# A change to a kernel

A Trainium2 kernel in raw Bass. Each change is traced through the code before it is run; then its result is given, and at the end why.

## The inputs

From the reference program:

~~~python
kernel_name = 'mk_hybrid_d1_jaxref_r4_8c7cec'
~~~

The reference program's inputs, by name, type and shape:

~~~text
L0_attn_a_x: float32 [4, 1024, 256]
L0_attn_a_Wd_q_w: float32 [256, 128]
L0_attn_a_Wd_q_b: float32 [128]
L0_attn_a_Wu_q_w: float32 [128, 256]
L0_attn_a_Wu_q_b: float32 [256]
L0_attn_a_Wq_r_w: float32 [128, 256]
L0_attn_a_Wq_r_b: float32 [256]
L0_attn_a_Wk_r_w: float32 [256, 256]
L0_attn_a_Wk_r_b: float32 [256]
L0_attn_a_Wd_kv_w: float32 [256, 128]
L0_attn_a_Wd_kv_b: float32 [128]
L0_attn_a_Wu_k_w: float32 [128, 256]
L0_attn_a_Wu_k_b: float32 [256]
L0_attn_a_Wu_v_w: float32 [128, 256]
L0_attn_a_Wu_v_b: float32 [256]
L0_attn_a_Wo_w: float32 [256, 256]
L0_attn_a_Wo_b: float32 [256]
L0_attn_b_W_x: float32 [256, 256]
L0_attn_b_W_z: float32 [256, 256]
L0_attn_b_W_params: float32 [96, 256]
L0_attn_b_conv_w: float32 [256, 1, 4]
L0_attn_b_W_dt: float32 [256, 64]
L0_attn_b_b_dt: float32 [256]
L0_attn_b_A_log: float32 [256, 16]
L0_attn_b_D_param: float32 [256]
L0_attn_b_W_out: float32 [256, 256]
L0_ffn_W_fc: float32 [1024, 256]
L0_ffn_W_proj: float32 [256, 1024]
~~~

## The kernel

This version passes the check below. Parts that the changes do not touch are left out, as marked.

~~~python
import numpy as np
from contextlib import ExitStack
import concourse.bass as bass
from concourse import mybir
F32 = mybir.dt.float32
BF16 = mybir.dt.bfloat16
I32 = mybir.dt.int32
ALU = mybir.AluOpType
ACT = mybir.ActivationFunctionType
AX_X = mybir.AxisListType.X
P = 128
B, S, D = 4, 1024, 256
T = B * S
TW = 512
NT = T // TW
TPB = S // TW
DC = D // P
# ... lines 18 to 23 left out
FF = 4 * D
FC = FF // P
BLOCKS = TW // P
R = 64
NS = 16
TAPS = 4
# ... lines 30 to 33 left out
SROWS = len(Q_PARTS) * HD
MROWS = SROWS + 3
# ... lines 36 to 70 left out
class Mem:
# ... lines 72 to 74 left out
    def sb(self, name, shape, dt=F32, side=None):
        return self.ctx.enter_context(self.nc.sbuf_tensor(name, shape, dt, side=side))
    def bank(self, name):
        return self.ctx.enter_context(self.nc.psum_tensor(name, [P, TW], F32))
    def sem(self, name):
        sem = self.ctx.enter_context(self.nc.semaphore(name))
# ... lines 81 to 91 left out
def project(nc, io, x, vT, split_scr, begun):
    SIDES = 2
    with ExitStack() as ctx:
# ... lines 95 to 149 left out
        def _(sp):
            def load_x(t):
                if t >= 2:
                    sp.wait_ge(norm.scaled, BLOCKS * (t - 1))
                sp.dma_start(x[:, BLOCKS * t:BLOCKS * t + BLOCKS], x_dram[t]).then_inc(x_in[t % 2], 16)
# ... lines 155 to 220 left out
        def _(pe):
# ... lines 222 to 226 left out
            def latent(t, u):
# ... lines 228 to 231 left out
                for k in range(DC):
                    mm = nc.tensor.matmul(lat_bank[:], (wdq, wdkv)[u][:, k], xn[:, t % 2, k], start=(k == 0), stop=(k == DC - 1))
                mm.then_inc(proj_ready, 1)
            def rotary(t, side):
                for c in range(DC):
                    cols = slice(c * P, (c + 1) * P)
                    if side == 1:
                        if t:
                            pe.wait_ge(rotated, (t - 1) * SIDES * ROTS + ROTS + 2 * c + 2)
                        for k in range(DC):
                            mm = nc.tensor.matmul(rot_bank[c], wkr[:, k, cols], xn[:, t % 2, k],
                                                  start=(k == 0), stop=(k == DC - 1))
                    else:
                        pe.wait_ge(latent_kept, t * 2 + 2)
                        pe.wait_ge(rotated, t * SIDES * ROTS + 2 * c + 2)
                        mm = nc.tensor.matmul(rot_bank[c], wq[:, 1, cols], ct[:, 0], start=True, stop=True)
                    mm.then_inc(proj_ready, 1)
            def compact(t, side):
                for c in range(DC):
# ... lines 251 to 253 left out
                    mm = nc.tensor.matmul(comp_bank[c], wkc[:, cols] if side == 1 else wq[:, 0, cols], ct[:, side],
                                          start=True, stop=True)
                    mm.then_inc(proj_ready, 1)
            def values(t):
                pe.wait_ge(latent_kept, t * 2 + 1)
                pe.wait_ge(norm.kept, t * DC + DC)
                for pair in range(2):
                    for j in range(2):
                        tok = slice((2 * pair + j) * P, (2 * pair + j + 1) * P)
                        mm = nc.tensor.matmul(tr_bank[pair][:, j * D:(j + 1) * D], ct[:, 1, tok], wv[:], start=True, stop=True)
                    mm.then_inc(proj_ready, 1)
# ... lines 265 to 278 left out
            for c in range(DC):
                mm = nc.tensor.matmul(bias_bank[:, 0:D], bv_wide[:, c], wo[:, c], start=(c == 0), stop=(c == DC - 1))
            mm.then_inc(bias_made, 1)
            pe.wait_ge(stack_in, 2 * STACK_LOAD)
            for n in range(PAIRS):
# ... lines 284 to 290 left out
                for kh in range(2):
                    mm = nc.tensor.matmul(max_banks[n % 2][:, kh], begun["qs0"][0:SROWS, half, j, qt * P:(qt + 1) * P],
                                          begun["ks0"][0:SROWS, j, kh * TW:(kh + 1) * TW], start=True, stop=True)
                mm.then_inc(unit_ready, 1)
# ... lines 295 to 299 left out
        def _(act):
            nc.scalar.preload_act_table_set("natural_log_exp_and_others")
# ... lines 302 to 324 left out
            norm.guess(nc, act, 0)
            norm.scale(nc, act, 0, 0)
            norm.guess(nc, act, 1)
            keep_xn(0)
            act.wait_ge(consts_in, CONSTS)
            for t in range(NT):
# ... lines 331 to 342 left out
                if t + 2 < NT:
                    norm.guess(nc, act, t + 2)
# ... lines 345 to 445 left out
def attend(nc, io, x, vT, split_scr, begun, o_scr, recip_scr, early, done_with):
# ... lines 447 to 452 left out
    with ExitStack() as ctx:
# ... lines 454 to 466 left out
        score_bank = [m.ctx.enter_context(nc.psum_tensor(f"score_bank{i}", [P, 2, TW], F32)) for i in range(2)]
# ... lines 468 to 591 left out
        def _(pe):
# ... lines 593 to 605 left out
            def scores(g, r, s, pair):
                pe.wait_ge(probs_ready, g * 2 * STEPS + 2 * s + pair + 1)
                qh, kt = s // QT, s % QT
                for j in (2 * pair, 2 * pair + 1):
                    mm = nc.tensor.matmul(score_bank[pair][:, j % 2], ks[r][0:MROWS, j, kt * P:(kt + 1) * P],
                                          qs[r][0:MROWS, qh, j, :], start=True, stop=True)
                mm.then_inc(scores_ready, 1)
# ... lines 613 to 640 left out
            def pv(g, r, s):
# ... lines 642 to 648 left out
                for j in range(G):
                    mm = nc.tensor.matmul(o_bank[32 * j:32 * j + 32, :], vg[r][:, kt, j], probs[:, s % 2, j],
                                          start=(kt == 0), stop=(kt == QT - 1))
                mm.then_inc(pv_done, 1)
# ... lines 653 to 711 left out
class TokenNorm:
    def __init__(self, m, x, ident, tag, scaled_x=None):
        self.x, self.ident = x, ident
        self.stats, self.moments = m.sb("stats" + tag, [P, BLOCKS, 6]), m.sb("moments" + tag, [P, BLOCKS, 2])
        self.log_var, self.guess_rs, self.step, self.rs, self.neg_mean = (
            m.sb(n + tag, [P, BLOCKS]) for n in ("log_var", "guess_rs", "step", "rs", "neg_mean"))
        self.eps_col = m.sb("eps_col" + tag, [P, 1])
        self.scaled_x = m.sb("scaled_x" + tag, [P, BLOCKS, D]) if scaled_x is None else scaled_x
# ... lines 720 to 724 left out
    def statistics(self, nc, dve, k, t):
        if k:
            dve.wait_ge(self.guessed, 2 * k)
        for b in range(BLOCKS):
            nc.vector.bn_stats(self.stats[:, b], self.x[:, BLOCKS * t + b]).then_inc(self.counted, 1)
        for b in range(BLOCKS):
            dve.wait_ge(self.counted, BLOCKS * k + b + 1)
            nc.vector.bn_aggr(self.moments[:, b], self.stats[:, b]).then_inc(self.moments_made, 1)
    def guess(self, nc, act, k):
        if k:
            act.wait_ge(self.factors, k)
        else:
            act.wait_ge(self.set, 1)
        act.wait_ge(self.moments_made, BLOCKS * k + BLOCKS)
        nc.scalar.activation(self.log_var[:], self.moments[:, :, 1], ACT.Ln, bias=self.eps_col[:]).then_inc(self.guessed, 1)
        act.wait_ge(self.guessed, 2 * k + 1)
        nc.scalar.activation(self.guess_rs[:], self.log_var[:], ACT.Exp, scale=-0.5).then_inc(self.guessed, 1)
    def finish(self, nc, dve, k):
# ... lines 743 to 749 left out
        if k:
            dve.wait_ge(self.scaled, BLOCKS * k)
# ... lines 752 to 756 left out
    def scale(self, nc, act, k, t):
# ... lines 758 to 760 left out
        for b in range(BLOCKS):
            nc.scalar.activation(self.scaled_x[:, b], self.x[:, BLOCKS * t + b], ACT.Identity, bias=self.neg_mean[:, b:b + 1],
                                 scale=self.rs[:, b:b + 1]).then_inc(self.scaled, 1)
    def turn(self, nc, pe, k, banks):
        for b in range(BLOCKS):
            pe.wait_ge(self.scaled, BLOCKS * k + b + 1)
            for c in range(DC):
                mm = nc.tensor.transpose(banks[c][:, b * P:(b + 1) * P], self.scaled_x[:, b, c * P:(c + 1) * P], self.ident[:])
                if b == BLOCKS - 1:
                    mm.then_inc(self.turned, 1)
# ... lines 771 to 774 left out
def merge_heads(nc, io, x, o_scr, recip_scr, early, xn, ident, more_loads):
    with ExitStack() as ctx:
# ... lines 777 to 786 left out
        more_in, ident_in = m.sem("more_in_mh"), m.sem("ident_in_mh")
# ... lines 788 to 795 left out
        def _(sp):
# ... lines 797 to 807 left out
            for dst, src in more_loads:
                sp.dma_start(dst, src).then_inc(more_in, 16)
            sp.wait_ge(more_in, 16 * len(more_loads))
        @block.tensor
        def _(pe):
# ... lines 813 to 821 left out
            def project(t):
# ... lines 823 to 825 left out
                for b in range(BLOCKS):
                    for k in range(DC):
                        mm = nc.tensor.matmul(out_bank[t % 2][b // 2][:, b % 2 * D:(b % 2 + 1) * D],
                                              o_n[:, t % 2, k, b * P:(b + 1) * P], wo[:, k],
                                              start=(k == 0), stop=(k == DC - 1))
                    if b % 2:
                        mm.then_inc(out_ready, 1)
            spread_tile(0)
            for t in range(NT):
                if t + 1 < NT:
                    spread_tile(t + 1)
                if t == NT - 1:
                    pe.wait_ge(ident_in, 16)
                    norm.turn(nc, pe, 0, turn_bank)
                project(t)
        @block.gpsimd
        def _(pool):
            norm.start_pool(nc)
        @block.scalar
        def _(act):
            norm.guess(nc, act, 0)
            norm.scale(nc, act, 0, 0)
            norm.keep(nc, act, 0, turn_bank, lambda c: xn[:, 0, c])
        @block.vector
        def _(dve):
            def divide(t):
                if t >= LOADED:
                    dve.wait_ge(heads_in[t % LOADED], 16 * DC * (t // LOADED))
                if t >= 2:
                    dve.wait_ge(out_ready, DC * (t - 1))
                for c in range(DC):
                    dve.wait_ge(spread, DC * t + c + 1)
                    nc.vector.tensor_tensor(o_n[:, t % 2, c], o_in[:, t % LOADED, c], spread_bank[c][:], ALU.mult)\
                        .then_inc(divided, 1)
            def add(t):
                for i in range(2):
                    dve.wait_ge(out_ready, 2 * t + i + 1)
                    part = x[:, BLOCKS * t + 2 * i:BLOCKS * t + 2 * i + 2]
                    nc.vector.tensor_tensor(part, out_bank[t % 2][i][:].rearrange("p (j d) -> p j d", d=D), part, ALU.add)\
                        .then_inc(x_new, 1)
            divide(0)
            dve.wait_ge(sums_in, 16)
            split_recips(nc, dve, sums, recip_parts, recip_split)
            for t in range(NT):
                if t + 1 < NT:
                    divide(t + 1)
                if t == 3:
                    dve.wait_ge(x_new, 2)
                    norm.statistics(nc, dve, 0, 0)
                if t == 5:
                    norm.finish(nc, dve, 0)
                add(t)
def feed_weights(m, io, tag):
    wfc, wpr, xn = m.sb("wfc" + tag, [P, DC, FF]), m.sb("wpr" + tag, [P, FC, D]), m.sb("xn" + tag, [P, 2, DC, TW])
    return wfc, wpr, xn, [(wfc[:], io["W_fcT"].rearrange("(c p) f -> p c f", p=P)),
                          (wpr[:], io["W_projT"].rearrange("(f p) d -> p f d", p=P))]
BC = 6
SPLIT = 8
XN = 3
def first_scan_tile(m):
# ... lines 886 to 892 stand in the diff
    begun["bc_in"] = [m.sem(f"bc_in{i}") for i in range(BC)]
    begun["xn_out"], begun["xn_in"] = [m.sem(f"xn_out{i}") for i in range(2)], [m.sem(f"xn_in{i}") for i in range(XN)]
    begun["pads_out"] = m.sem("pads_out")
    return begun
def xn_tile(xn_scr, t):
    return xn_scr[t // TPB, :, :, TAPS - 1 + t % TPB * TW:TAPS - 1 + (t % TPB + 1) * TW]
def load_xn(sp, xn, xn_scr, t, xn_out, xn_in):
    sp.wait_ge(xn_out[t % 2], 16 * (t // 2 + 1))
    if t % TPB:
        sp.wait_ge(xn_out[(t - 1) % 2], 16 * ((t - 1) // 2 + 1))
    sp.dma_start(xn[:, t % XN], xn_scr[t // TPB, :, :, t % TPB * TW:t % TPB * TW + TAPS - 1 + TW]).then_inc(xn_in[t % XN], 16)
def bc_rows(bc_scr, t, n):
    return bc_scr[t].rearrange("(g n) t -> n g t", n=NS)[n].partition_broadcast(P)
def feed_forward(nc, x, tag, given, ident, out=None, xn_first=None, io=None, xn_scan=None, xn_scr=None, more_loads=(), w=None,
                 begun=None, bc_scr=None):
    BANKS = 4
    HALVES = 2
    with ExitStack() as ctx:
        m = Mem(nc, ctx)
        wfc, wpr, xn = given
        relu = m.sb("relu" + tag, [P, 2, TW])
        hid = m.sb("hid" + tag, [P, FC, TW])
        count = m.sb("count" + tag, [P, BLOCKS, D])
        own = TokenNorm(m, x, ident, tag + "o")
        hid_bank = [m.bank(f"hid_bank{i}" + tag) for i in range(BANKS)]
        y_bank = [m.bank(f"y_bank{i}" + tag) for i in range(HALVES)]
        turn_bank = [m.bank(f"turn_bank{c}" + tag) for c in range(DC)]
        hid_ready, relu_ready, hid_kept, y_ready, fired, x_new = (
            m.sem(n + tag) for n in ("hid_ready", "relu_ready", "hid_kept", "y_ready", "fired", "x_new"))
        if out is not None:
            x_out = m.sb("x_out" + tag, [P, BLOCKS, D])
            sent = [m.sem(f"sent{i}" + tag) for i in range(HALVES)]
            out_tiles = out.rearrange("b (i j p) d -> (b i) p j d", j=BLOCKS, p=P)
        if begun is not None:
            (exp_a, decay_set, small_summed, consts_set, taps_set, diag_set, bc_out_done, par_made, par_kept, u_made, u_kept,
             dt_made, split, soft_made, soft_step, one_made, bc_in, xn_out, xn_in, pads_out) = (begun[n] for n in (
                 "exp_a", "decay_set", "small_summed", "consts_set", "taps_set", "diag_set", "bc_out_done", "par_made",
# ... lines 930 to 941 stand in the diff
            return xn_first(c) if xn_first is not None and t == 0 else xn[:, t % 2, c]
        def y_of(b):
            return y_bank[b // 2][:, b % 2 * D:(b % 2 + 1) * D]
        @block.sync
        def _(sp):
            if begun is not None:
                for dst, src in more_loads:
                    sp.dma_start(dst, src).then_inc(more_in, 16)
                sp.wait_ge(consts_set, 1)
                for b in range(B):
                    sp.dma_start(xn_scr[b, :, :, 0:TAPS - 1], pads[:]).then_inc(pads_out, 16)
                sp.wait_ge(pads_out, 16 * B)
                for t in range(NT):
                    if t == NT - 1:
                        sp.wait_ge(par_kept, 1)
                        sp.dma_start(bc_scr[0], begun["par"][R:R + 2 * NS]).then_inc(bc_out_done, 16)
                        sp.wait_ge(bc_out_done, 16)
                        for n in range(BC):
                            sp.dma_start(begun["bc"][:, n], bc_rows(bc_scr, 0, n)).then_inc(bc_in[n], 16)
                    sp.wait_ge(forth.kept, DC * t + DC)
                    sp.dma_start(xn_tile(xn_scr, t), xn_out_sb[:, t % 2]).then_inc(xn_out[t % 2], 16)
                    if t < XN:
                        load_xn(sp, xn_scan, xn_scr, t, xn_out, xn_in)
# ... lines 965 to 972 stand in the diff
                for t in range(NT):
                    for i in range(HALVES):
                        sp.wait_ge(x_new, HALVES * t + i + 1)
                        sp.dma_start(out_tiles[t][:, 2 * i:2 * i + 2], x_out[:, 2 * i:2 * i + 2]).then_inc(sent[i], 16)
                for i in range(HALVES):
                    sp.wait_ge(sent[i], 16 * NT)
        @block.gpsimd
        def _(pool):
            own.start_pool(nc)
            if begun is not None:
                forth.start_pool(nc)
                nc.gpsimd.memset(pads[:], 0.0).then_inc(consts_set, 1)
                nc.gpsimd.memset(begun["ones"][:], 1.0).then_inc(consts_set, 1)
                pool.wait_ge(decay_set, 6)
                pool.wait_ge(more_in, LOADS)
                nc.gpsimd.tensor_tensor(begun["rec_diag"][:], ident[:].unsqueeze(1).to_broadcast([P, DC * NS, P]),
                                        a_rec.rearrange("p f n -> p (f n)").unsqueeze(2).to_broadcast([P, DC * NS, P]),
                                        ALU.mult).then_inc(diag_set, 1)
        @block.tensor
        def _(pe):
            def hidden(t, f):
                if t * FC + f >= BANKS:
                    pe.wait_ge(hid_kept, t * FC + f + 1 - BANKS)
                for c in range(DC):
                    mm = nc.tensor.matmul(hid_bank[f % BANKS][:], wfc[:, c, f * P:(f + 1) * P], xn_of(t, c),
                                          start=(c == 0), stop=(c == DC - 1))
                mm.then_inc(hid_ready, 1)
            def project(t, f, b):
                pe.wait_ge(hid_kept, t * FC + f + 1)
                if t and f == 0:
                    pe.wait_ge(fired, LIF_STEPS * (HALVES * (t - 1) + b // 2 + 1))
# ... lines 1004 to 1009 stand in the diff
                for f in range(FC):
                    hidden(t, f)
                    if f >= 3:
                        for b in (0, 2):
                            project(t, f - 3, b)
                    if f == FC - 2 and t and begun is not None:
                        pe.wait_ge(own.kept, DC * t)
                        forth.turn(nc, pe, t - 1, turn_bank)
                for f in range(FC - 3, FC):
                    for b in (0, 2):
                        project(t, f, b)
                if t + 1 < NT:
                    if t and begun is not None:
                        pe.wait_ge(forth.kept, DC * t)
# ... lines 1024 to 1052 stand in the diff
                    .then_inc(small_summed, 1)
        @block.scalar
        def _(act):
            def keep_forth(t):
                if t >= 2:
                    act.wait_ge(xn_out[t % 2], 16 * (t // 2))
                forth.keep(nc, act, t, turn_bank, lambda c: xn_out_sb[:, t % 2, c])
            for t in range(NT):
                if begun is not None and t == NT - 1:
                    act.wait_ge(more_in, LOADS)
                    nc.scalar.activation(a_den, neg_a, ACT.Exp).then_inc(exp_a, 1)
                for f in range(FC):
                    act.wait_ge(hid_ready, t * FC + f + 1)
                    if t * FC + f >= 2:
                        act.wait_ge(hid_kept, t * FC + f - 1)
                    nc.scalar.activation(relu[:, f % 2], hid_bank[f % BANKS][:], ACT.Relu).then_inc(relu_ready, 1)
                    if begun is not None and t:
                        if f == 3:
                            forth.guess(nc, act, t - 1)
                        if f == 4:
                            forth.scale(nc, act, t - 1, t - 1)
                        if f == FC - 1:
                            keep_forth(t - 1)
                    if t + 1 < NT:
                        if f == 5:
                            own.guess(nc, act, t)
                        if f == 6:
                            own.scale(nc, act, t, t + 1)
                if t + 1 < NT:
                    own.keep(nc, act, t, turn_bank, lambda c: xn[:, (t + 1) % 2, c])
# ... lines 1083 to 1089 stand in the diff
                    nc.scalar.activation(relu_part[:, f], dt_banks[f][:], ACT.Relu, bias=w["b_dt"][:, f:f + 1])\
                        .then_inc(split, 1)
# ... lines 1092 to 1098 stand in the diff
                    act.wait_ge(split, 5 + f)
# ... lines 1100 to 1111 stand in the diff
                seen = (t * HALVES + i) * LIF_STEPS
                n, y = count[:, 2 * i:2 * i + 2], y_bank[i][:].rearrange("p (j d) -> p j d", d=D)
                dve.wait_ge(y_ready, t * BLOCKS + 3 + i)
                nc.vector.tensor_scalar(n, y, THETA[0], None, ALU.is_gt).then_inc(fired, 1)
                for k in range(1, LIF_STEPS):
                    dve.wait_ge(fired, seen + k)
                    nc.vector.scalar_tensor_tensor(n, y, THETA[k], n, ALU.is_gt, ALU.add).then_inc(fired, 1)
                dve.wait_ge(fired, seen + LIF_STEPS)
                part = x[:, BLOCKS * t + 2 * i:BLOCKS * t + 2 * i + 2]
                if out is not None and t:
                    dve.wait_ge(sent[i], 16 * t)
                nc.vector.scalar_tensor_tensor(part if out is None else x_out[:, 2 * i:2 * i + 2], n, 1.0 / LIF_STEPS, part,
                                               ALU.mult, ALU.add).then_inc(x_new, 1)
            def make_taps(tap):
                dve.wait_ge(more_in, LOADS)
                nc.vector.tensor_tensor(w["wtap"][:, tap], w["wtap"][:, tap], w["wx"][:], ALU.mult).then_inc(taps_set, 1)
            def make_weights():
                for c in range(DC):
                    nc.vector.tensor_scalar(begun["d_diag"][:, c], ident[:], w["d_par"][:, c:c + 1], None, ALU.mult)\
                        .then_inc(taps_set, 1)
                dve.wait_ge(exp_a, 1)
                nc.vector.tensor_scalar(a_col, a_den, -1.0, None, ALU.mult).then_inc(decay_set, 1)
                dve.wait_ge(decay_set, 1)
                nc.vector.tensor_scalar(is_small, a_den, 1e-8, None, ALU.is_lt).then_inc(decay_set, 1)
                dve.wait_ge(decay_set, 2)
                nc.vector.tensor_scalar(not_small, is_small, -1.0, 1.0, ALU.mult, ALU.add).then_inc(decay_set, 1)
                dve.wait_ge(decay_set, 3)
                nc.vector.scalar_tensor_tensor(a_den, a_col, 1e-10, not_small, ALU.add, ALU.mult).then_inc(decay_set, 1)
                dve.wait_ge(decay_set, 4)
                nc.vector.tensor_tensor(a_den, a_den, is_small, ALU.add).then_inc(decay_set, 1)
                dve.wait_ge(decay_set, 5)
                nc.vector.reciprocal(a_rec, a_den).then_inc(decay_set, 1)
                nc.vector.tensor_copy(neg_a, is_small).then_inc(decay_set, 1)
                dve.wait_ge(decay_set, 7)
                nc.vector.tensor_reduce(begun["small_any"][:], neg_a.rearrange("p c n -> p (c n)"), AX_X, ALU.add)\
                    .then_inc(decay_set, 1)
            for t in range(NT):
                for f in range(FC):
                    dve.wait_ge(relu_ready, t * FC + f + 1)
                    nc.vector.scalar_tensor_tensor(hid[:, f], hid_bank[f % BANKS][:], 0.0, relu[:, f % 2],
                                                   ALU.max, ALU.mult).then_inc(hid_kept, 1)
                    if begun is not None and t:
                        if f == 2:
                            dve.wait_ge(x_new, HALVES * t)
                            forth.statistics(nc, dve, t - 1, t - 1)
                        if f == 3:
                            forth.finish(nc, dve, t - 1)
                    if t + 1 < NT:
                        if f == 4:
                            own.statistics(nc, dve, t, t + 1)
                        if f == 5:
                            own.finish(nc, dve, t)
                    if begun is not None and t == NT - 1 and f >= FC - TAPS:
                        make_taps(f - (FC - TAPS))
                if begun is not None and t == NT - 1:
# ... lines 1167 to 1169 left out
            if begun is not None:
                dve.wait_ge(x_new, HALVES * NT)
                forth.statistics(nc, dve, NT - 1, NT - 1)
                forth.finish(nc, dve, NT - 1)
                for f in range(DC):
                    bank = dt_banks[f][:]
                    dve.wait_ge(one_made, f + 1)
                    nc.vector.scalar_tensor_tensor(bank, bank, 1.0, e_part[:, f], ALU.subtract, ALU.subtract)\
# ... lines 1178 to 1180 left out
                    nc.vector.tensor_tensor(bank, log_part[:, f], bank, ALU.subtract).then_inc(soft_step, 1)
                    dve.wait_ge(soft_step, 2 * f + 2)
                    nc.vector.tensor_tensor(begun["dt"][:, 0, f], bank, relu_part[:, f], ALU.add).then_inc(soft_made, 1)
                dve.wait_ge(small_summed, 1)
                nc.vector.tensor_copy(begun["small_int"][:], dt_banks[0][0:1, 0:1]).then_inc(decay_set, 1)
def scan_weights(m, io):
    w = {n: m.sb(n + "_s", shape) for n, shape in (
        ("wx", [P, DC, D]), ("wz", [P, DC, D]), ("wout", [P, DC, D]), ("wpar", [P, DC, R + 2 * NS]), ("wdt", [R, D]),
        ("wtap", [P, TAPS, DC, D]), ("b_dt", [P, DC]), ("d_par", [P, DC]), ("ident", [P, P]), ("decay", [P, 6, DC, NS]))}
    loads = [(to, io[n].rearrange("(c p) n -> p c n", p=P)) for to, n in
             ((w["wx"][:], "W_xT"), (w["wz"][:], "W_zT"), (w["wout"][:], "W_outT"), (w["wpar"][:], "W_paramsT"),
              (w["decay"][:, 0], "A_log"))]
    loads += [(w["wdt"][:], io["W_dtT"]), (w["b_dt"][:], io["b_dt"]), (w["d_par"][:], io["D_param"])]
    loads += [(w["wtap"][:, :, c, :], io["conv"].partition_broadcast(P)) for c in range(DC)]
    return w, loads
def scan(nc, io, x, xn, xn_scr, w, begun, bc_scr, next_loads, xn_next):
    RING = 6
    OUTS = 5
# ... lines 1199 to 1202 left out
    with ExitStack() as ctx:
        m = Mem(nc, ctx)
        wz, wout, wtap, wpar, wdt, b_dt = (w[n] for n in ("wz", "wout", "wtap", "wpar", "wdt", "b_dt"))
        a_col, is_small = w["decay"][:, 1], w["decay"][:, 2]
        d_diag, rec_diag, ones, small_int, par, dt, bc = (begun[n] for n in (
            "d_diag", "rec_diag", "ones", "small_int", "par", "dt", "bc"))
        u = [begun["u0"], m.sb("u1", [P, DC, TW])]
        state = m.sb("state", [P, DC, NS])
        e_part, relu_part, log_part = (m.sb(n, [P, DC, TW]) for n in ("e_part", "relu_part", "log_part"))
# ... lines 1212 to 1216 left out
        norm = TokenNorm(m, x, w["ident"], "_nx", e_part[:].rearrange("p c (j d) -> p (c j) d", d=D))
# ... lines 1218 to 1222 left out
        par_made, par_kept, u_made, u_kept, dt_made, split, soft_made, soft_step, one_made = (begun[n] for n in (
            "par_made", "par_kept", "u_made", "u_kept", "dt_made", "split", "soft_made", "soft_step", "one_made"))
        xn_out, xn_in = begun["xn_out"], begun["xn_in"]
# ... lines 1226 to 1232 left out
        def xn_of(t, c, back=0):
            return xn[:, t % XN, c, TAPS - 1 - back:TAPS - 1 - back + TW]
        def x_of(t, i):
            return x[:, BLOCKS * t + 2 * i:BLOCKS * t + 2 * i + 2]
# ... lines 1237 to 1245 left out
        def _(sp):
            def bc_out(t):
                sp.wait_ge(par_kept, t + 1)
                sp.dma_start(bc_scr[t], par[R:R + 2 * NS]).then_inc(bc_out_done, 16)
            for t in range(NT):
                sp.wait_ge(bc_out_done, 16 * (t + 1))
                for n in range(NS):
                    g = t * NS + n
                    if n == 8 and t and t + 2 < NT:
                        sp.wait_ge(z_made, DC * t)
                        load_xn(sp, xn, xn_scr, t + 2, xn_out, xn_in)
                    if n == 12 and t + 1 < NT:
                        bc_out(t + 1)
                    if t == NT - 1 and n == 2:
                        sp.wait_ge(u_made, DC * NT)
                        sp.wait_ge(taps_set, TAPS + DC)
                        for dst, src in next_loads:
                            sp.dma_start(dst, src).then_inc(next_in, 16)
                    if g >= BC:
                        sp.wait_ge(*weighted_by(g - BC))
                        sp.dma_start(bc[:, g % BC], bc_rows(bc_scr, t, n)).then_inc(bc_in[g % BC], 16)
            sp.wait_ge(next_in, 16 * len(next_loads))
        @block.gpsimd
        def _(pool):
            norm.start_pool(nc)
            def make_input(g):
                t = g // NS
                pool.wait_ge(bc_in[g % BC], 16 * (g // BC) + 16)
# ... lines 1274 to 1279 left out
                nc.gpsimd.tensor_tensor(ring[:, g % RING], u[t % 2][:], bc[:, g % BC, 0:1].to_broadcast([P, DC, TW]),
                                        ALU.mult).then_inc(inputs, 1)
            def weigh(g):
# ... lines 1283 to 1285 left out
                nc.gpsimd.tensor_tensor(outs[:, g % OUTS], ring[:, g % RING],
                                        bc[:, g % BC, 1:2].to_broadcast([P, DC, TW]), ALU.mult).then_inc(weighted, 1)
# ... lines 1288 to 1295 left out
        def _(pe):
            def product(bank, pairs, done):
                for k, (to, x) in enumerate(pairs):
                    mm = nc.tensor.matmul(bank, to, x, start=(k == 0), stop=(k == len(pairs) - 1))
                mm.then_inc(done, 1)
            def parameters(t):
                pe.wait_ge(xn_in[t % XN], 16 * (t // XN + 1))
                if t > TPB:
                    pe.wait_ge(x_new, 2 * (t - TPB) - 1)
                elif t == TPB:
                    pe.wait_ge(soft_made, DC * t)
                product(w0[0:R + 2 * NS], [(wpar[:, c], xn_of(t, c)) for c in range(DC)], par_made)
            def u_taps(t, f, taps, bank):
                for tap in taps:
                    for c in range(DC):
                        mm = nc.tensor.matmul(bank, wtap[:, tap, c, f * P:(f + 1) * P], xn_of(t, c, TAPS - 1 - tap),
                                              start=(tap == 0 and c == 0), stop=(tap == TAPS - 1 and c == DC - 1))
                if taps[-1] == TAPS - 1:
                    mm.then_inc(u_made, 1)
            def step_size(t, f, bank):
                product(bank, [(wdt[:, f * P:(f + 1) * P], par[0:R])], dt_made)
            def z_half(t, f, bank):
                product(bank, [(wz[:, c, f * P:(f + 1) * P], xn_of(t, c)) for c in range(DC)], z_made)
            def out(t, i, bank):
                pe.wait_ge(gated, DC * t + DC)
                for b in (2 * i, 2 * i + 1):
                    for f in range(DC):
                        mm = nc.tensor.matmul(bank[:, b % 2 * D:(b % 2 + 1) * D], gy[:, f, b * P:(b + 1) * P], wout[:, f],
                                              start=(f == 0), stop=(f == DC - 1))
                mm.then_inc(out_made, 1)
            def unit_sum(g):
# ... lines 1327 to 1330 left out
                for f in range(DC):
                    mm = nc.tensor.matmul(y_bank[f][:], rec_diag[:, f * NS + n], outs[:, g % OUTS, f],
# ... lines 1333 to 1336 left out
                mm.then_inc(summed, 1)
            pe.wait_ge(diag_set, 1)
            pe.wait_ge(u_kept, DC)
            for t in range(NT):
                more = t + 1 < NT
                for n in range(NS):
# ... lines 1343 to 1345 left out
                    if more:
                        if n == 3:
                            parameters(t + 1)
# ... lines 1349 to 1353 left out
                        if n == 5:
                            pe.wait_ge(par_kept, t + 2)
# ... lines 1356 to 1358 left out
                            u_taps(t + 1, 0, (3,), w1[:])
                        if n == 8:
                            pe.wait_ge(split, SPLIT * (t + 1) + 2)
                            step_size(t + 1, 1, w0[:])
                        if n == 9:
                            pe.wait_ge(u_kept, DC * (t + 1) + 1)
                            u_taps(t + 1, 1, (0, 1), w1[:])
                        if n == 10:
                            u_taps(t + 1, 1, (2, 3), w1[:])
                    if n == 13:
                        if more:
                            pe.wait_ge(u_kept, DC * (t + 1) + DC)
                        else:
                            pe.wait_ge(norm.kept, DC)
                        z_half(t, 0, w1[:])
                    if n == 15:
                        pe.wait_ge(z_kept, DC * t + 1)
                        z_half(t, 1, w1[:])
                    if t and more and n == 15:
                        pe.wait_ge(soft_made, DC * (t + 2))
                        out(t - 1, 0, w0)
                    if not more and n == 5:
                        pe.wait_ge(x_new, 2 * (t - 1))
                        out(t - 1, 0, w0)
                    if not more and n == 6:
                        out(t - 1, 1, w1)
                    if not more and n == 10:
                        pe.wait_ge(x_new, 2 * t)
                        norm.turn(nc, pe, 0, (w0, w1))
                    if t * NS + n >= LAG:
                        unit_sum(t * NS + n - LAG)
            for g in range(UNITS - LAG, UNITS):
                unit_sum(g)
            pe.wait_ge(norm.kept, DC)
            out(NT - 1, 0, w0)
            out(NT - 1, 1, w1)
        @block.scalar
        def _(act):
            def keep_par(t):
                act.wait_ge(par_made, t + 1)
                if t:
                    act.wait_ge(bc_out_done, 16 * t)
                    act.wait_ge(dt_made, DC * t)
                nc.scalar.activation(par[:], w0[0:R + 2 * NS], ACT.Copy).then_inc(par_kept, 1)
            def silu_u(t, f, bank):
                act.wait_ge(u_made, DC * t + f + 1)
                if t >= 2:
                    act.wait_ge(summed, (t - 1) * NS)
                nc.scalar.activation(u[t % 2][:, f], bank, ACT.Silu).then_inc(u_kept, 1)
            def silu_z(t, f, bank):
                act.wait_ge(z_made, DC * t + f + 1)
                if t >= 2:
                    act.wait_ge(gated, DC * (t - 1))
# ... lines 1412 to 1417 stand in the diff
                    act.wait_ge(soft_made, DC * t)
                nc.scalar.activation(e_part[:, f], bank, ACT.Abs, bias=b_dt[:, f:f + 1]).then_inc(split, 1)
                nc.scalar.activation(relu_part[:, f], bank, ACT.Relu, bias=b_dt[:, f:f + 1]).then_inc(split, 1)
            def soft_exp(t, f):
                act.wait_ge(split, SPLIT * t + 2 * f + 1)
                nc.scalar.activation(e_part[:, f], e_part[:, f], ACT.Exp, scale=-1.0).then_inc(split, 1)
            def soft_log(t):
                nc.scalar.preload_act_table_set("natural_log")
                for f in range(DC):
                    act.wait_ge(split, SPLIT * t + 5 + f)
                    nc.scalar.activation(log_part[:, f], e_part[:, f], ACT.Ln, bias=ones[:]).then_inc(split, 1)
            def soft_one(t, f, bank):
                act.wait_ge(split, SPLIT * t + 4)
                if f:
                    act.wait_ge(soft_made, DC * t + f)
                nc.scalar.activation(bank, e_part[:, f], ACT.Identity, bias=ones[:]).then_inc(one_made, 1)
            def make_decay(g):
                t, n = g // NS, g % NS
                for f in range(DC):
                    if n == 0:
                        act.wait_ge(soft_made, DC * t + f + 1)
                    if g >= 2:
                        act.wait_ge(scanned, DC * (g - 2) + f + 1)
                        if on_dve(g - 2):
                            act.wait_ge(*weighted_by(g - 2))
                            if (g - 2) // NS % TPB == 0:
                                act.wait_ge(state_kept, states_before(g - 2) + 1)
                    nc.scalar.activation(a_bank[g % 2][:, f], dt[:, t % 2, f], ACT.Exp, scale=a_col[:, f, n:n + 1])\
                        .then_inc(decays, 1)
            def keep_state(g):
                t, n = g // NS, g % NS
                if t % TPB == 0:
                    act.wait_ge(scanned, DC * g + DC)
                    if on_dve(g):
                        act.wait_ge(*weighted_by(g))
                    if t >= TPB:
                        act.wait_ge(scanned, DC * (g - NS) + DC)
                    h = a_bank[g % 2] if on_dve(g) else ring[:, g % RING]
                    nc.scalar.activation(state[:, :, n], h[:, :, TW - 1], ACT.Copy).then_inc(state_kept, 1)
            for t in range(NT):
                more = t + 1 < NT
                for n in range(NS):
                    g = t * NS + n
                    if g >= 2 and on_dve(g - 2):
                        keep_state(g - 2)
                    make_decay(g)
                    if g >= 2 and not on_dve(g - 2):
                        keep_state(g - 2)
                    if t and n == 0:
                        silu_z(t - 1, 1, w1[:])
                        exp_tables()
                    if more:
# ... lines 1470 to 1473 left out
                        if n == 8:
                            silu_u(t + 1, 0, w1[:])
                            exp_tables()
# ... lines 1477 to 1480 left out
                        if n == 10:
                            soft_log(t + 1)
                            exp_tables()
                        if n == 11:
                            soft_one(t + 1, 0, w0[:])
                        if n == 12:
                            silu_u(t + 1, 1, w1[:])
                            exp_tables()
                            soft_one(t + 1, 1, w0[:])
                    if not more:
                        if n == 6:
                            norm.guess(nc, act, 0)
# ... lines 1493 to 1497 left out
                    if n == 14:
                        silu_z(t, 0, w1[:])
                        exp_tables()
                    if not more and n == 15:
                        silu_z(t, 1, w1[:])
                        exp_tables()
# ... lines 1504 to 1506 left out
        def _(dve):
            def soft(t, f, bank):
                i = DC * t + f
                dve.wait_ge(one_made, i + 1)
                nc.vector.scalar_tensor_tensor(bank, bank, 1.0, e_part[:, f], ALU.subtract, ALU.subtract)\
# ... lines 1512 to 1514 left out
                nc.vector.tensor_tensor(bank, log_part[:, f], bank, ALU.subtract).then_inc(soft_step, 1)
# ... lines 1516 to 1518 left out
                nc.vector.tensor_tensor(dt[:, t % 2, f], bank, relu_part[:, f], ALU.add).then_inc(soft_made, 1)
# ... lines 1520 to 1554 left out
            def weigh(g):
# ... lines 1556 to 1558 left out
                nc.vector.tensor_tensor(outs[:, g % OUTS], a_bank[g % 2][:], bc[:, g % BC, 1:2].to_broadcast([P, DC, TW]),
# ... lines 1560 to 1602 left out
def lay_out(v):
# ... lines 1604 to 1614 left out
    out = {
# ... lines 1616 to 1624 left out
        "W_outT": mb("W_out").T, "conv": mb("conv_w").reshape(D, TAPS).T, "b_dt": cols(mb("b_dt")),
# ... lines 1626 to 1628 left out
def program(nc, io, out):
# ... lines 1630 to 1633 left out
    xn_scr = nc.dram_tensor("xn_scr", (B, P, DC, TAPS - 1 + S), F32, kind="Internal").ap()
    with ExitStack() as ctx:
# ... lines 1636 to 1643 left out
        with ExitStack() as second:
            m = Mem(nc, second)
            xn_scan = m.sb("xn_s", [P, XN, DC, TAPS - 1 + TW])
            w, loads = scan_weights(m, io)
            wpr_last = m.sb("wpr_f2", [P, FC, D])
            ident = w["ident"]
            with ExitStack() as feed:
# ... lines 1651 to 1654 left out
                feed_forward(nc, x, "_f1", given[:3], ident, io=io, xn_scan=xn_scan, xn_scr=xn_scr, more_loads=loads, w=w,
                             begun=begun, bc_scr=bc_scr)
            wfc_last = w["wtap"][:].rearrange("p k c d -> p (k c d)").rearrange("p (c f) -> p c f", c=DC)
            def xn_next(c):
                return xn_scan[:, (NT + 1) % XN, c, 0:TW]
            scan(nc, io, x, xn_scan, xn_scr, w, begun, bc_scr,
# ... lines 1661 to 1674 left out
~~~

## The check

Each version is built for the chip and then run in the instruction-level simulator with its race detector on. The run must end, and the outputs must be finite and agree with the reference within bounds. A version can fail by a data race, a semaphore race, a deadlock, NaN or inf, wrong values, a read of memory that it has not written, or a refusal by the build. The simulator fills memory that was never written with NaN and refuses most reads of bytes that still belong to an earlier tile.

## Change 1, to the kernel above

~~~diff
--- before.py
+++ after.py
@@ -886,7 +886,7 @@
     begun = {n: m.sb(n, shape, dt, side="right") for n, shape, dt in (
         ("d_diag", [P, DC, P], F32), ("rec_diag", [P, DC * NS, P], F32), ("ones", [P, 1], F32),
         ("small_any", [P, 1], F32), ("small_int", [1, 1], I32), ("par", [R + 2 * NS, TW], F32),
-        ("dt", [P, 2, DC, TW], F32), ("u0", [P, DC, TW], F32), ("bc", [P, BC, 2, TW], F32))}
+        ("dt", [P, 2, DC, TW], F32), ("u0", [P, DC, TW], F32), ("bc", [P, BC, 2, TW], F32), ("xn_out_sb", [P, 2, DC, TW], F32))}
     begun.update({n: m.sem(n + "_s") for n in (
         "exp_a", "decay_set", "small_summed", "consts_set", "taps_set", "diag_set", "bc_out_done", "par_made", "par_kept",
         "u_made", "u_kept", "dt_made", "split", "soft_made", "soft_step", "one_made")})
@@ -930,12 +930,12 @@
                  "par_kept", "u_made", "u_kept", "dt_made", "split", "soft_made", "soft_step", "one_made", "bc_in",
                  "xn_out", "xn_in", "pads_out"))
             neg_a, a_col, is_small, not_small, a_den, a_rec = (w["decay"][:, i] for i in range(6))
-            e_part, relu_part, log_part = (hid[:, 2 * i:2 * i + 2] for i in range(3))
+            e_part, relu_part, log_part = (m.sb(n + tag, [P, DC, TW]) for n in ("e_part", "relu_part", "log_part"))
             LOADS = 16 * len(more_loads)
             par_bank, dt_banks, u_banks = hid_bank[0], hid_bank[1:3], (hid_bank[3], hid_bank[0])
             more_in = m.sem("more_in" + tag)
             forth = TokenNorm(m, x, ident, tag + "s")
-            xn_out_sb = m.sb("xn_out_sb", [P, 2, DC, TW])
+            xn_out_sb = begun["xn_out_sb"]
             pads = m.sb("pads", [P, DC, TAPS - 1])
         block = ctx.enter_context(nc.Block())
         def xn_of(t, c):
@@ -965,8 +965,6 @@
                 sp.wait_ge(more_in, LOADS)
                 for t in range(XN):
                     sp.wait_ge(xn_in[t], 16)
-                for t in (NT - 2, NT - 1):
-                    sp.wait_ge(xn_out[t % 2], 16 * (t // 2 + 1))
                 for n in range(BC):
                     sp.wait_ge(bc_in[n], 16)
             if out is not None:
@@ -1004,6 +1002,27 @@
                 mm = nc.tensor.matmul(y_of(b), hid[:, f, b * P:(b + 1) * P], wpr[:, f], start=(f == 0), stop=(f == FC - 1))
                 if f == FC - 1:
                     mm.then_inc(y_ready, 1)
+            def parameters():
+                pe.wait_ge(more_in, LOADS)
+                pe.wait_ge(xn_in[0], 16)
+                pe.wait_ge(hid_kept, NT * FC - BANKS + 1)
+                for c in range(DC):
+                    mm = nc.tensor.matmul(par_bank[0:R + 2 * NS], w["wpar"][:, c], xn_scan[:, 0, c, TAPS - 1:TAPS - 1 + TW],
+                                          start=(c == 0), stop=(c == DC - 1))
+                mm.then_inc(par_made, 1)
+            def step_sizes():
+                pe.wait_ge(par_kept, 1)
+                pe.wait_ge(hid_kept, NT * FC)
+                for f in range(DC):
+                    nc.tensor.matmul(dt_banks[f][:], w["wdt"][:, f * P:(f + 1) * P], begun["par"][0:R], start=True, stop=True)\
+                        .then_inc(dt_made, 1)
+            def scan_input(f):
+                for tap in range(TAPS):
+                    for c in range(DC):
+                        mm = nc.tensor.matmul(u_banks[f][:], w["wtap"][:, tap, c, f * P:(f + 1) * P],
+                                              xn_scan[:, 0, c, tap:tap + TW],
+                                              start=(tap == 0 and c == 0), stop=(tap == TAPS - 1 and c == DC - 1))
+                mm.then_inc(u_made, 1)
             for t in range(NT):
                 if t:
                     pe.wait_ge(own.kept, DC * t)
@@ -1024,29 +1043,19 @@
                     elif t:
                         pe.wait_ge(own.kept, DC * t)
                     own.turn(nc, pe, t, turn_bank)
+                last = begun is not None and t == NT - 1
+                if last:
+                    parameters()
                 for b in (1, 3):
                     for f in range(FC):
                         project(t, f, b)
+                    if last and b == 1:
+                        step_sizes()
             if begun is not None:
-                pe.wait_ge(more_in, LOADS)
-                pe.wait_ge(xn_in[0], 16)
-                for c in range(DC):
-                    mm = nc.tensor.matmul(par_bank[0:R + 2 * NS], w["wpar"][:, c], xn_scan[:, 0, c, TAPS - 1:TAPS - 1 + TW],
-                                          start=(c == 0), stop=(c == DC - 1))
-                mm.then_inc(par_made, 1)
-                pe.wait_ge(par_kept, 1)
-                for f in range(DC):
-                    nc.tensor.matmul(dt_banks[f][:], w["wdt"][:, f * P:(f + 1) * P], begun["par"][0:R], start=True, stop=True)\
-                        .then_inc(dt_made, 1)
                 pe.wait_ge(taps_set, TAPS + DC)
-                for f in range(DC):
-                    for tap in range(TAPS):
-                        for c in range(DC):
-                            mm = nc.tensor.matmul(u_banks[f][:], w["wtap"][:, tap, c, f * P:(f + 1) * P],
-                                                  xn_scan[:, 0, c, tap:tap + TW],
-                                                  start=(tap == 0 and c == 0), stop=(tap == TAPS - 1 and c == DC - 1))
-                    mm.then_inc(u_made, 1)
+                scan_input(0)
                 forth.turn(nc, pe, NT - 1, turn_bank)
+                scan_input(1)
                 pe.wait_ge(decay_set, 8)
                 pe.wait_ge(soft_made, DC)
                 nc.tensor.matmul(dt_banks[0][0:1, 0:1], begun["small_any"][:], begun["ones"][:], start=True, stop=True)\
@@ -1083,7 +1092,6 @@
             if begun is not None:
                 act.wait_ge(par_made, 1)
                 nc.scalar.activation(begun["par"][:], par_bank[0:R + 2 * NS], ACT.Copy).then_inc(par_kept, 1)
-                act.wait_ge(y_ready, NT * BLOCKS)
                 for f in range(DC):
                     act.wait_ge(dt_made, f + 1)
                     nc.scalar.activation(e_part[:, f], dt_banks[f][:], ACT.Abs, bias=w["b_dt"][:, f:f + 1]).then_inc(split, 1)
@@ -1092,7 +1100,6 @@
                 for f in range(DC):
                     act.wait_ge(split, 2 * f + 1)
                     nc.scalar.activation(e_part[:, f], e_part[:, f], ACT.Exp, scale=-1.0).then_inc(split, 1)
-                forth.guess(nc, act, NT - 1)
                 nc.scalar.preload_act_table_set("natural_log")
                 act.wait_ge(consts_set, 2)
                 for f in range(DC):
@@ -1100,12 +1107,14 @@
                     nc.scalar.activation(log_part[:, f], e_part[:, f], ACT.Ln, bias=begun["ones"][:]).then_inc(split, 1)
                 for f in range(DC):
                     nc.scalar.activation(dt_banks[f][:], e_part[:, f], ACT.Identity, bias=begun["ones"][:]).then_inc(one_made, 1)
+                nc.scalar.preload_act_table_set("natural_log_exp_and_others")
+                forth.guess(nc, act, NT - 1)
                 forth.scale(nc, act, NT - 1, NT - 1)
                 for f in range(DC):
                     act.wait_ge(u_made, f + 1)
                     nc.scalar.activation(begun["u0"][:, f], u_banks[f][:], ACT.Silu).then_inc(u_kept, 1)
-                nc.scalar.preload_act_table_set("natural_log_exp_and_others")
-                keep_forth(NT - 1)
+                    if f == 0:
+                        keep_forth(NT - 1)
         @block.vector
         def _(dve):
             def fire(t, i):
@@ -1412,6 +1421,7 @@
                 nc.scalar.activation(sz[:, t % 2, f], bank, ACT.Silu).then_inc(z_kept, 1)
             def exp_tables():
                 nc.scalar.preload_act_table_set("natural_log_exp_and_others")
+            exp_tables()
             def soft_split(t, f, bank):
                 act.wait_ge(dt_made, DC * t + f + 1)
                 if t:
~~~

### Trace

1. The hunks in order.
- `begun` gains "xn_out_sb" [P, 2, DC, TW], on the right side.
- `e_part`, `relu_part` and `log_part` become own tiles instead of views of `hid`. `xn_out_sb` is taken from `begun`.
- SP loses its final waits on `xn_out`.
- PE gains `parameters`, `step_sizes` and `scan_input`. The first two now run inside trip t = 7, and `forth.turn` sits between the two halves of `scan_input`.
- ACT loses the wait `y_ready, NT * BLOCKS`. `forth.guess(7)` moves after the Identity writes, with a table preload before it, and `keep_forth(7)` moves between the two Silu.
- `scan` calls `exp_tables()` at the head of its ACT program.

2. Space in feed_forward `_f1`. Bytes per partition:
- x 32768, scan weights 17424, `xn_s` 12360, `wpr_f2` 8192, giving 70744.
- `begun`: 1024 + 16384 + 12 + 2048 + 8192 + 4096 + 24576 = 56332, plus the new 8192 = 64524.
- Given wfc, wpr and xn: 24576. relu 4096, hid 16384, count 4096, two norms about 8616, pads 24, three new tiles 12288.

The sum is 205348, against about 208 KiB. It fits with about 7 KiB over for padding.

3. Space in `scan`, where the extra 8192 also stays. Common part: 70744 + 64524 = 135268. Printed shapes give u1 4096, state 128 and the three parts 12288. By use, ring is 6 × 4096 = 24576, outs 20480, sz 8192, gy 4096 and the norm about 212. The sum of these is 209336, leaving about 3,500 bytes. The lines that declare ring, outs, sz and gy (within 1212 to 1216) are left out, so a further large tile cannot be excluded, but every buffer named in the printed uses is counted. It fits on that reckoning, with the narrowest margin of the change.

4. Can a DMA out of `xn_out_sb` still run when the block ends? The removed waits covered tiles 6 and 7. The tile now lives in `begun`, no printed line writes it after `keep_forth(7)`, and its bytes are not freed before `scan`. The DRAM side is read by `load_xn`. In `scan` it is called for tiles 3 to 7. Tile 6 waits `xn_out[0]` >= 64. Tile 7 waits `xn_out[1]` >= 64 and, because 7 % 2 is 1, `xn_out[0]` >= 64. Each total includes the last store on its semaphore. `sp.wait_ge(xn_out[t % 2], 16 * (t // 2 + 1))` closes it.

5. Could two stores share one `xn_out` semaphore in flight? `keep_forth(7)` first waits `xn_out[1]` >= 48, which is the stores of tiles 1, 3 and 5. The store of tile 7 waits `forth.kept` >= 16, hence follows that. The partial counts cannot mix.

6. `parameters()` writes hid_bank[0]. Its last hidden use is f = 4 of t = 7, index 60, and DVE's product out of it raises `hid_kept` to 61. The wait is NT·FC − BANKS + 1 = 64 − 4 + 1 = 61. ACT's Relu read of that bank precedes through `relu_ready`. The operands `wpar` and `xn_scan[:, 0]` are covered by `more_in` at LOADS and `xn_in[0]` at 16. SP issues that load at its trip t = 0, long before its own wait on `par_kept`, so no cycle there.

7. `step_sizes()` runs after the f loop of b = 1. It waits `par_kept` 1 and `hid_kept` 64, so banks 1 and 2 (f = 5 and 6) are evacuated. Does `par_kept` depend on later PE work? ACT reaches the par copy after its t = 7 loop. That loop needs `hid_ready` up to 64 and `forth.turn(6)`, issued at f = 6, both earlier on PE. `keep_forth(6)` needs `xn_out[0]` >= 48, stored at SP's trip 4. All come before, so PE proceeds to b = 3.

8. Accumulation groups in y_bank. Group b = 1 is complete over f = 0 to 7 before `step_sizes` and b = 3 is in the other bank. The inserted matmuls start in hid banks, whose zero regions are separate; per the Trainium skill's PSUM page a `first_mm` clears only its own bank. `y_ready` still rises in the order b = 0, 2, 1, 3, so `fire(7, 0)` at 31 and `fire(7, 1)` at 32 mean the right groups.

9. With `y_ready` gone, ACT writes `e_part` while PE still reads `hid` for b = 3. The parts are now `m.sb(n + tag, [P, DC, TW])`, distinct from `hid`. The names "e_part_f1" and so on do not collide with `scan`'s. First writes are Abs to `e_part`, Relu to `relu_part` and Ln to `log_part`. Exp waits `split` 2f + 1, Ln waits 5 + f, and the increments (4, then 2, then 2) are unchanged, since `guess` never touches `split`. No overlap arises.

10. Moving `guess(7)` behind the Identity writes: DVE does `statistics(7)` and `finish(7)` before it waits `one_made`. ACT's Identity needs only `split`, so it raises `one_made` without DVE. `guess(7)` needs `moments_made` 32, after `x_new` 16, after `fire`, after b = 3; PE's b = 3 waits only on items in step 7. `finish(7)` then gets `guessed`, ACT gets the factors for `scale(7)`, and DVE goes on to the soft steps. No circle. ACT writes and DVE's soft steps on dt_banks are ordered by `one_made, f + 1`, and ACT leaves those two banks after them.

11. PE tail. `scan_input(0)` writes hid_bank[3], whose f = 7 product is in `hid_kept` 64. `taps_set` 6 covers the wtap products. `forth.turn(7)` waits `scaled`, which ACT raises without needing PE's later work. Its turn_bank contents from tile 6 were copied by `keep_forth(6)`, earlier on ACT's strict FIFO than the par copy that PE has waited for. `scan_input(1)` writes hid_bank[0], already copied by `par_kept`. It needs nothing from ACT's keep, so the ACT order Silu 0, keep, Silu 1 matches PE's order `u_made` 1, turned, `u_made` 2.

12. Final small matmul: dt_banks[0] is rewritten after `soft_made` 2, and DVE reads it after `small_summed`. Unchanged and still ordered.

13. Tables. `natural_log_exp_and_others` is preloaded before `guess`, which uses Ln and Exp. The Silu set stays active at the block's end, and `scan` calls `exp_tables()` after its definition and before any Exp. The body of `keep` is left out; the ScalarE page says cheap functions such as copy and identity sit in every set.

14. For the second feed, `begun` is None: `last` is False, and `e_part` and `xn_out_sb` are not reached. `bc` order on SP is unchanged, with `par_kept` merely earlier.

15. Weighing: no certain fault was met. The riskiest new access is the store of tile 7 left in flight past the block, which `load_xn`'s waits and the longer life of `xn_out_sb` close. The remaining doubt is space in `scan`, with declaring lines unseen. The version is expected to pass.

Verdict before the run: it passes the check (chance of passing: 83 in 100).

### Result

The version passed the check.

## Why change 1 passed

A near version failed with a data race:

~~~text
RaceCondition: Single-core race (core 0)
WRITE(hid_f1) without proper synchronization with prior op READ(hid_f1) which is PE instruction #3895, but this WRITE is only synchronized with PE instructions through #3893.
Prior Instruction I-7166 :  PE Matmult wait:S[fired_f1]>=70 out=[dt.float32@y_bank1_f1_set+256:[[512, 128], [1, 256]]] in=[dt.float32@wpr_f1_set:[[2048, 128], [1, 256]], dt.float32@hid_f1_set+384:[[4096, 128], [1, 128]]] start_tensor_calc=True stop_tensor_calc=False tile_size=(128, 128) tile_position=(0, 0) 
[cut]
~~~

From that version to this one:

~~~diff
--- before.py
+++ after.py
@@ -931,5 +931,5 @@
                  "xn_out", "xn_in", "pads_out"))
             neg_a, a_col, is_small, not_small, a_den, a_rec = (w["decay"][:, i] for i in range(6))
-            e_part, relu_part, log_part = (hid[:, 2 * i:2 * i + 2] for i in range(3))
+            e_part, relu_part, log_part = (m.sb(n + tag, [P, DC, TW]) for n in ("e_part", "relu_part", "log_part"))
             LOADS = 16 * len(more_loads)
             par_bank, dt_banks, u_banks = hid_bank[0], hid_bank[1:3], (hid_bank[3], hid_bank[0])
@@ -1055,6 +1055,6 @@
                 pe.wait_ge(taps_set, TAPS + DC)
                 scan_input(0)
+                forth.turn(nc, pe, NT - 1, turn_bank)
                 scan_input(1)
-                forth.turn(nc, pe, NT - 1, turn_bank)
                 pe.wait_ge(decay_set, 8)
                 pe.wait_ge(soft_made, DC)
@@ -1093,6 +1093,4 @@
                 act.wait_ge(par_made, 1)
                 nc.scalar.activation(begun["par"][:], par_bank[0:R + 2 * NS], ACT.Copy).then_inc(par_kept, 1)
-                act.wait_ge(hid_kept, NT * FC)
-                act.wait_ge(y_ready, NT * BLOCKS - 2)
                 for f in range(DC):
                     act.wait_ge(dt_made, f + 1)
@@ -1116,6 +1114,6 @@
                     act.wait_ge(u_made, f + 1)
                     nc.scalar.activation(begun["u0"][:, f], u_banks[f][:], ACT.Silu).then_inc(u_kept, 1)
-                nc.scalar.preload_act_table_set("natural_log_exp_and_others")
-                keep_forth(NT - 1)
+                    if f == 0:
+                        keep_forth(NT - 1)
         @block.vector
         def _(dve):
@@ -1424,4 +1422,5 @@
             def exp_tables():
                 nc.scalar.preload_act_table_set("natural_log_exp_and_others")
+            exp_tables()
             def soft_split(t, f, bank):
                 act.wait_ge(dt_made, DC * t + f + 1)
~~~

The easiest break was the three softplus buffers. In the passing kernel they were views, `hid[:, 2 * i:2 * i + 2]`, and `act.wait_ge(y_ready, NT * BLOCKS)` kept ACT off them until all 32 groups of `hid` reads had ended. This change drops that wait and starts `step_sizes()` between the groups b = 1 and b = 3. What keeps it right is `m.sb(n + tag, [P, DC, TW])`: the buffers no longer share bytes with `hid`, so no order against b = 3 is needed.

The near version kept the views and waited `y_ready, NT * BLOCKS - 2`. In the order b = 0, 2, 1, 3 a count of 30 covers only b = 0 and 2 of the last tile. The message prints the unordered read: `hid_f1_set+384` into `y_bank1_f1_set+256`, which is f = 0 of b = 3. The write is cut off. It is likely the Abs into `e_part[:, 0]`, that is `hid[:, 0]`, after `dt_made` 1; "synchronized with PE instructions through #3893" then fits the first step-size matmul, two before #3895.

The rule comes from the message: a write needs proper synchronization with the prior read. The new tiles remove the overlap, so the dropped waits on `hid_kept` and `y_ready` have nothing left to guard there. The chip itself was not run.

The trace in hindsight. Step 9 decided it: it saw ACT writing while PE reads `hid` for b = 3 and closed that with the distinct tiles. Step 10 is false in "PE's b = 3 waits only on items in step 7": at f = 0 `project` also waits on `fired`, a semaphore step 7 does not name, and the near message prints it as `fired_f1` >= 70. It is raised by `fire(6, 1)`, which needs only PE work of trip 6, so no circle follows. Its "ACT's Identity needs only `split`" is short too: ACT first passes `act.wait_ge(consts_set, 2)`, raised by Pool, and the `dt_made` behind `split` follows `hid_kept` 64 from DVE's earlier loop; neither closes a circle. Step 2 recounts to 205348 bytes, and the buffers that step 3 lists add up to 209336. Step 3 rested on the left-out declarations, step 13 on the left-out body of `keep`. The pass settles the space doubt of step 15 for the build, and the question of a circle in steps 7 and 10 in the simulator.

To carry over. When a wait is weakened or dropped to start work earlier, list the buffers that alias what the other engine still reads, and check that either the wait count covers the last such read or the buffers have bytes of their own.
